# A change to a kernel

A Trainium2 kernel in raw Bass for eight cores. Each change is traced through the code before it is run; then its result is given, and at the end why.

## The inputs

The reference program's inputs, by name, type and shape, before any split over the cores:

~~~text
r_num_features: float32 [2048, 13]
r_cat_features: int32 [2048, 26]
L0_rec_W_num: float32 [13, 64]
L0_rec_b_num: float32 [13, 64]
L0_rec_cat_tables: float32 [26, 1250, 64]
L0_rec_W_Q: float32 [3, 64, 64]
L0_rec_W_K: float32 [3, 64, 64]
L0_rec_W_V: float32 [3, 64, 64]
L0_rec_W_O: float32 [3, 64, 64]
L0_rec_W_Res: float32 [3, 64, 64]
L0_rec_W_final: float32 [1, 2496]
L0_rec_b_final: float32 [1]
~~~

## The kernel

This version passes the check below.

~~~python
from contextlib import ExitStack
import concourse.bass as bass
from concourse import mybir
F32 = mybir.dt.float32
I32 = mybir.dt.int32
U32 = mybir.dt.uint32
ALU = mybir.AluOpType
ACT = mybir.ActivationFunctionType
AX = mybir.AxisListType.X
B, NUM_NUM, NUM_CAT, VOCAB = 2048, 13, 26, 1250
E, L, H = 64, 3, 2
F = NUM_NUM + NUM_CAT
D = E // H
SCALE = float(D) ** -0.5
P = 128
CORES = 8
PER_CORE = B // CORES
J = 3
T = 2
G = 2
TOK = J * F
HALF = P // G
QROWS = HALF + F
GROUP = T * J
GROUPS = -(-PER_CORE // GROUP)
CHUNKS = -(-GROUPS // G)
NT = G * T
COLS = CHUNKS * NT
CAT_ROWS = J * NUM_CAT
NUM_ROWS = J * NUM_NUM
MAIN_GROUP = 2 * CAT_ROWS // 3
REST_GROUP = CAT_ROWS - MAIN_GROUP
WIDE = G * MAIN_GROUP
RESTS = 2 * G
assert RESTS * REST_GROUP == WIDE and CHUNKS % 2 == 0
PAIRS = CHUNKS // 2
PARTS, ROWS = 1, GROUPS * J
ZROWS = CHUNKS * J
AHEAD, PAST = 3, 4
STEPS = range(-AHEAD, CHUNKS + PAST)
def groups_in(c):
    return min(G, GROUPS - c * G)
def rows_in(c):
    return HALF * (groups_in(c) - 1) + F
def recsys_attention(nc, num, cat, tables, w_key, w_val, wres_t, w_fin, b_fin, out):
    with ExitStack() as ctx:
        def sb(name, shape, dt=F32):
            return ctx.enter_context(nc.sbuf_tensor(name, shape, dt))
        def bank(name):
            return ctx.enter_context(nc.psum_tensor(name, [P, 512], F32))
        def sem(name):
            return ctx.enter_context(nc.semaphore(name))
        def each_layer(name, layers=L):
            return [sem(f"{name}{n}") for n in range(layers)]
        key_in = sb("key_in", [E, L, T + 1, E])
        wk_sb, wq_sb = key_in[:, :, 0:T, :], key_in[:, :, T, :]
        val_in = sb("val_in", [E, L, T + 1, E])
        wv_sb, wo_sb = val_in[:, :, 0:T, :], val_in[:, :, T, :]
        key_w = sb("key_w", [P, L, H, E])
        val_w = sb("val_w", [P, L - 1, H, E])
        res_w = sb("res_w", [P, L - 1, E])
        fin_in = sb("fin_in", [E, F + T * E])
        fin_w, wres_sb = fin_in[:, 0:F], fin_in[:, F:]
        mixed_w = sb("mixed_w", [E, H, T, E])
        out_w = sb("out_w", [P, H, F])
        skip_w = sb("skip_w", [P, F])
        fin_b = sb("fin_b", [ZROWS, 1])
        ident = sb("ident", [P, P])
        same = sb("same", [P, J])
        halves = sb("halves", [P, T])
        pairs = sb("pairs", [QROWS, G])
        cat_sb = sb("cat_sb", [CAT_ROWS, COLS + 1], I32)
        cat_all = sb("cat_all", [CAT_ROWS, COLS + 1])
        cat_f, base_f = cat_all[:, 0:COLS], cat_all[:, COLS:]
        neg_f = sb("neg_f", [CAT_ROWS, COLS])
        row_f = sb("row_f", [CAT_ROWS, COLS])
        main_f, main_neg = [sb(name, [WIDE, CHUNKS * T]) for name in ("main_f", "main_neg")]
        main_base = sb("main_base", [WIDE, 1])
        row_main = sb("row_main", [WIDE, CHUNKS, T], U32)
        row_rest = sb("row_rest", [WIDE, PAIRS, T], U32)
        slide = sb("slide", [CAT_ROWS, 2 * MAIN_GROUP + WIDE])
        slide_rest = sb("slide_rest", [CAT_ROWS, 2 * MAIN_GROUP + WIDE])
        num_in = sb("num_in", [G * NUM_ROWS, CHUNKS * T + 2 * E])
        num_sb, num_w, num_b = num_in[:, 0:CHUNKS * T], num_in[:, CHUNKS * T:CHUNKS * T + E], num_in[:, CHUNKS * T + E:]
        tok_main = sb("tok_main", [WIDE, CHUNKS, T, E])
        tok_rest = sb("tok_rest", [WIDE, PAIRS, T, E])
        tok_num = sb("tok_num", [G * NUM_ROWS, 2, T, E])
        tok_mul = sb("tok_mul", [G * NUM_ROWS, T, E])
        x = [sb(f"x{n}", [P, 2, G, TOK]) for n in range(L)]
        keys = [sb(f"keys{n}", [P, G, J, H, F]) for n in range(L)]
        vals = [sb(f"vals{n}", [TOK, T, G, H, E]) for n in range(L - 1)]
        probs = [[sb(f"probs{n}", [QROWS, T, H, J, F])] for n in range(L - 1)]
        probs.append([sb(f"probs{L - 1}_{k}", [QROWS, T, H, J, F]) for k in range(2)])
        top = [sb(f"top{n}", [QROWS, T, H, J]) for n in range(L)]
        den = [sb(f"den{n}", [QROWS, T, H, J]) for n in range(L)]
        inv = [sb(f"inv{n}", [QROWS, T, H, J]) for n in range(L)]
        mix = [sb(f"mix{n}", [TOK, T * H, J, G, F]) for n in range(L - 1)]
        worth = sb("worth", [QROWS, T, H, J, F])
        gain = sb("gain", [QROWS, T, H, J, F])
        skip = sb("skip", [P, G, J, F])
        num_h = sb("num_h", [QROWS, T, H, J])
        part_h = sb("part_h", [QROWS, T, H, J])
        partial = sb("partial", [QROWS, T, CHUNKS, J])
        partial_skip = sb("partial_skip", [P, G, CHUNKS, J])
        z, size, ez, y = [sb(name, [ZROWS, G, T]) for name in ("z", "size", "ez", "y")]
        ps_key, ps_x = bank("ps_key"), bank("ps_x")
        ps_ty = ctx.enter_context(nc.psum_tensor("ps_ty", [P, G, 512], F32))
        ps_y = ps_ty[:, 1, :]
        ps_s = ctx.enter_context(nc.psum_tensor("ps_s", [P, T, 512], F32))
        ps_val = ctx.enter_context(nc.psum_tensor("ps_val", [P, T, 512], F32))
        kq_loaded = sem("kq_loaded")
        vo_loaded = sem("vo_loaded")
        res_loaded = sem("res_loaded")
        num_loaded = sem("num_loaded")
        fin_loaded = sem("fin_loaded")
        cat_loaded = sem("cat_loaded")
        blank = sem("blank")
        masks_made = sem("masks_made")
        key_prod = sem("key_prod")
        val_prod = sem("val_prod")
        out_prod = sem("out_prod")
        mixed_kept = sem("mixed_kept")
        key_kept = sem("key_kept")
        val_kept = sem("val_kept")
        out_kept = sem("out_kept")
        idx_step = sem("idx_step")
        slides_made = sem("slides_made")
        main_placed = sem("main_placed")
        rest_placed = sem("rest_placed")
        main_step = sem("main_step")
        rest_idx = sem("rest_idx")
        zeroed = sem("zeroed")
        mul_done = sem("mul_done")
        num_ready = sem("num_ready")
        main_in = [sem(f"main_in{k}") for k in range(4)]
        rest_in = [sem(f"rest_in{k}") for k in range(2)]
        x_turned = sem("x_turned")
        x_ready = each_layer("x_ready")
        key_done = each_layer("key_done")
        key_ready = each_layer("key_ready")
        val_done = each_layer("val_done")
        val_ready = each_layer("val_ready")
        s_done = each_layer("s_done")
        top_ready = each_layer("top_ready")
        sub_ready = each_layer("sub_ready")
        exp_ready = each_layer("exp_ready")
        den_ready = each_layer("den_ready")
        inv_ready = each_layer("inv_ready")
        p_ready = each_layer("p_ready", L - 1)
        r_done = each_layer("r_done", L - 1)
        t_done = each_layer("t_done", L - 1)
        mix_ready = each_layer("mix_ready", L - 1)
        y_done = each_layer("y_done", L - 1)
        gain_ready = sem("gain_ready")
        skip_ready = sem("skip_ready")
        skip_summed = sem("skip_summed")
        num_done = sem("num_done")
        part_done = sem("part_done")
        fin_done = sem("fin_done")
        z_done = sem("z_done")
        e_done = sem("e_done")
        y_step = sem("y_step")
        written = sem("written")
        tab_rows = tables.rearrange("c v e -> (c v) e")
        TURNED = G * TOK + G * TOK % 2
        TILES = ((0, HALF), (HALF, TOK))
        last_l = L - 1
        MAIN_IDX_MADE = 4
        def chunks_at(i):
            return [i - lag if 0 <= i - lag < CHUNKS else None for lag in range(-AHEAD, PAST + 1)]
        def tokens_of(n, c):
            return x[n][:, c % 2, 0:groups_in(c)].rearrange("p g x -> p (g x)")
        def probs_of(n, c):
            return probs[n][c % len(probs[n])]
        def token_cols(c):
            return slice(c % 2 * G * TOK, (c % 2 + 1) * G * TOK)
        with nc.Block() as block:
            @block.sync
            def _(sp):
                sp.dma_start(cat_sb[:], cat).then_inc(cat_loaded, 16)
                sp.dma_start(val_in[:], w_val).then_inc(vo_loaded, 16)
                sp.dma_start(fin_in[:], w_fin).then_inc(fin_loaded, 16)
                for t in range(T):
                    sp.dma_start(res_w[E * t:E * (t + 1)], wres_t.rearrange("l i o -> i l o")).then_inc(res_loaded, 16)
                sp.wait_ge(y_step, 6)
                for g in range(G):
                    n = CHUNKS - (g >= groups_in(CHUNKS - 1))
                    sp.dma_start(out[0:GROUPS * J].rearrange("(s j) t -> s j t", j=J)[g:g + G * (n - 1) + 1:G],
                                 y[0:n * J, g, :]).then_inc(written, 16)
                sp.wait_ge(written, 16 * G)
            @block.gpsimd
            def _(pool):
                def gather_main(c, t):
                    if c >= 4:
                        pool.wait_ge(x_turned, c - 3)
                    pool.indirect_dma_start(
                        out=tok_main[:, c, t, :], out_offset=None, in_=tab_rows,
                        in_offset=bass.IndirectOffsetOnAxis(ap=row_main[:, c, t:t + 1], axis=0),
                    ).then_inc(main_in[c % 4], 16)
                def gather_rest(m, t):
                    if m >= 2:
                        pool.wait_ge(x_turned, 2 * m - 3)
                    pool.indirect_dma_start(
                        out=tok_rest[:, m, t, :], out_offset=None, in_=tab_rows,
                        in_offset=bass.IndirectOffsetOnAxis(ap=row_rest[:, m, t:t + 1], axis=0),
                    ).then_inc(rest_in[m % 2], 16)
                def gather_next(i, k):
                    m, odd = (i + 3) // 2, (i + 3) % 2
                    if 1 <= m < PAIRS:
                        if odd == 0:
                            if k < 2:
                                gather_main(2 * m, k)
                            else:
                                gather_rest(m, 0)
                        elif k == 0:
                            gather_rest(m, 1)
                        else:
                            gather_main(2 * m + 1, k - 1)
                def multiply_numbers(c):
                    if c:
                        pool.wait_ge(num_ready, c)
                    nc.gpsimd.tensor_tensor(
                        tok_mul[:], num_w.unsqueeze(1).to_broadcast([G * NUM_ROWS, T, E]),
                        num_sb[:, c * T:(c + 1) * T].unsqueeze(2).to_broadcast([G * NUM_ROWS, T, E]),
                        ALU.mult).then_inc(mul_done, 1)
                def add_bias(c):
                    pool.wait_ge(mul_done, c + 1)
                    if c >= 2:
                        pool.wait_ge(x_turned, c - 1)
                    nc.gpsimd.tensor_tensor(tok_num[:, c % 2], tok_mul[:],
                                            num_b.unsqueeze(1).to_broadcast([G * NUM_ROWS, T, E]), ALU.add).then_inc(num_ready, 1)
                def multiply_skip(c):
                    pool.wait_ge(x_ready[last_l], c + 1)
                    if c:
                        pool.wait_ge(skip_summed, c)
                    ng = groups_in(c)
                    nc.gpsimd.tensor_tensor(skip[:, 0:ng].rearrange("p g j f -> p (g j) f"),
                                            x[last_l][:, c % 2, 0:ng].rearrange("p g (j f) -> p (g j) f", j=J),
                                            skip_w[:].unsqueeze(1).to_broadcast([P, ng * J, F]), ALU.mult).then_inc(skip_ready, 1)
                def multiply_worth(c):
                    pool.wait_ge(val_ready[last_l], c + 1)
                    pool.wait_ge(exp_ready[last_l], c + 1)
                    if c:
                        pool.wait_ge(num_done, c)
                    rows = rows_in(c)
                    nc.gpsimd.tensor_tensor(gain[0:rows].rearrange("p t h j k -> p (t h j k)"),
                                            probs_of(last_l, c)[0:rows].rearrange("p t h j k -> p (t h j k)"),
                                            worth[0:rows].rearrange("p t h j k -> p (t h j k)"), ALU.mult).then_inc(gain_ready, 1)
                nc.gpsimd.memset(slide[:], 0.0).then_inc(slides_made, 1)
                pool.wait_ge(slides_made, 1)
                nc.gpsimd.affine_select(out=slide[:], in_=slide[:], compare_op=ALU.not_equal, fill=1.0, base=-MAIN_GROUP,
                                        pattern=[[1, 2 * MAIN_GROUP + WIDE]], channel_multiplier=-1).then_inc(slides_made, 1)
                pool.wait_ge(slides_made, 2)
                nc.gpsimd.affine_select(out=slide_rest[:], in_=slide[:], compare_op=ALU.is_ge, fill=0.0, base=-MAIN_GROUP,
                                        pattern=[[0, 2 * MAIN_GROUP + WIDE]], channel_multiplier=1).then_inc(slides_made, 1)
                nc.gpsimd.memset(ident[:], 0.0)
                nc.gpsimd.memset(same[:], 1.0).then_inc(blank, 1)
                pool.wait_ge(blank, 1)
                nc.gpsimd.affine_select(out=ident[:], in_=ident[:], compare_op=ALU.not_equal, fill=1.0, base=0,
                                        pattern=[[-1, P]], channel_multiplier=1)
                nc.gpsimd.affine_select(out=same[:], in_=same[:], compare_op=ALU.is_ge, fill=0.0, base=0,
                                        pattern=[[-F, J]], channel_multiplier=1).then_inc(blank, 1)
                pool.wait_ge(blank, 2)
                nc.gpsimd.affine_select(out=same[:], in_=same[:], compare_op=ALU.is_ge, fill=0.0, base=F - 1,
                                        pattern=[[F, J]], channel_multiplier=-1).then_inc(masks_made, 1)
                pool.wait_ge(main_step, MAIN_IDX_MADE)
                for t in range(T):
                    gather_main(0, t)
                pool.wait_ge(rest_idx, 1)
                for t in range(T):
                    gather_rest(0, t)
                pool.wait_ge(num_loaded, 16)
                multiply_numbers(0)
                add_bias(0)
                for t in range(T):
                    gather_main(1, t)
                for i in STEPS:
                    ahead3, ahead2, ahead1, this, past1, past2, past3, past4 = chunks_at(i)
                    gather_next(i, 0)
                    if ahead2:
                        multiply_numbers(ahead2)
                        add_bias(ahead2)
                    if past2 is not None:
                        multiply_skip(past2)
                    gather_next(i, 1)
                    if past3 is not None:
                        multiply_worth(past3)
                    gather_next(i, 2)
                for k in range(4):
                    pool.wait_ge(main_in[k], 16 * T * len(range(k, CHUNKS, 4)))
                for k in range(2):
                    pool.wait_ge(rest_in[k], 16 * T * len(range(k, PAIRS, 2)))
            @block.tensor
            def _(pe):
                def turn(c):
                    ng, m = groups_in(c), c // 2
                    x = ps_x[:, token_cols(c)].rearrange("p (g x) -> p g x", g=G)
                    pe.wait_ge(main_in[c % 4], 16 * T * (c // 4 + 1))
                    if c % 2 == 0:
                        pe.wait_ge(rest_in[m % 2], 16 * T * (m // 2 + 1))
                    pe.wait_ge(num_ready, c + 1)
                    if c:
                        pe.wait_ge(x_ready[0], c)
                    nc.tensor.transpose(x[:, :, 0:MAIN_GROUP], tok_main[:, c].rearrange("p t e -> p (t e)"), ident[0:WIDE, 0:WIDE])
                    if c % 2 == 0:
                        nc.tensor.transpose(ps_x[:, 0:RESTS * TOK].rearrange("p (n x) -> p n x", n=RESTS)[:, :, MAIN_GROUP:CAT_ROWS],
                                            tok_rest[:, m].rearrange("p t e -> p (t e)"), ident[0:WIDE, 0:WIDE])
                    rows = ng * NUM_ROWS
                    nc.tensor.transpose(x[:, 0:ng, CAT_ROWS:TOK], tok_num[0:rows, c % 2].rearrange("p t e -> p (t e)"),
                                        ident[0:rows, 0:rows]).then_inc(x_turned, 1)
                def project_keys(n, c):
                    for h in range(H):
                        for t in range(T):
                            half = slice(E * t, E * (t + 1))
                            last = nc.tensor.matmul(ps_key[half, h * G * TOK:h * G * TOK + groups_in(c) * TOK],
                                                    key_w[half, n, h, :], tokens_of(n, c)[half],
                                                    start=True, stop=True, skip_group_check=True)
                    last.then_inc(key_done[n], 1)
                def project_values(n, c):
                    for g in range(groups_in(c)):
                        for t in range(T):
                            half = slice(E * t, E * (t + 1))
                            for first, end in TILES:
                                last = nc.tensor.matmul(ps_val[first:end, t, g * H * E:(g + 1) * H * E], x[n][half, c % 2, g, first:end],
                                                        val_w[half, n, :, :].rearrange("p h e -> p (h e)"),
                                                        start=True, stop=True, skip_group_check=True)
                    last.then_inc(val_done[n], 1)
                def project_worth(c):
                    for h in range(H):
                        for g in range(groups_in(c)):
                            for t in range(T):
                                half = slice(E * t, E * (t + 1))
                                last = nc.tensor.matmul(ps_val[HALF * g:HALF * g + F, t, h * TOK:(h + 1) * TOK], out_w[half, h, :],
                                                        x[last_l][half, c % 2, g, :], start=True, stop=True, skip_group_check=True)
                    last.then_inc(val_done[last_l], 1)
                def turn_probs(n, c):
                    for t in range(T):
                        for h in range(H):
                            k = TURNED + (t * H + h) * F
                            for g in range(groups_in(c)):
                                rows = slice(HALF * g, HALF * g + F)
                                for first, end in TILES:
                                    last = nc.tensor.matmul(ps_ty[first:end, g, k:k + F],
                                                            probs[n][0][rows, t, h, :, :].rearrange("p j k -> p (j k)")[:, first:end],
                                                            ident[rows, rows], start=(g == 0), stop=True, skip_group_check=True)
                    last.then_inc(t_done[n], 1)
                def score(n, c):
                    for j in range(J):
                        for g in range(groups_in(c)):
                            for t in range(T):
                                half = slice(E * t, E * (t + 1))
                                to = ps_s[HALF * g:HALF * g + F, t, 0:H * TOK].rearrange("p (h j k) -> p h j k", h=H, j=J)
                                last = nc.tensor.matmul(to[:, :, j, :],
                                                        x[n][half, c % 2, g, j * F:(j + 1) * F],
                                                        keys[n][half, g, j, :, :],
                                                        start=True, stop=True, skip_group_check=True)
                    last.then_inc(s_done[n], 1)
                def skip_into(n, c):
                    for t in range(T):
                        half = slice(E * t, E * (t + 1))
                        last = nc.tensor.matmul(ps_y[half, 0:groups_in(c) * TOK], res_w[half, n, :], tokens_of(n, c)[half],
                                                start=True, stop=False, skip_group_check=True)
                    last.then_inc(r_done[n], 1)
                def mix_values(n, c):
                    for g in range(groups_in(c)):
                        for h in range(H):
                            for t in range(T):
                                last = nc.tensor.matmul(ps_y[E * t:E * (t + 1), g * TOK:(g + 1) * TOK], vals[n][:, t, g, h, :],
                                                        mix[n][:, t * H + h, :, g, :],
                                                        start=False, stop=(h == H - 1), skip_group_check=True)
                    last.then_inc(y_done[n], 1)
                def wait(s, count):
                    if count > 0:
                        pe.wait_ge(s, count)
                pe.wait_ge(idx_step, 1)
                pe.wait_ge(slides_made, 2)
                for of, to in ((cat_all[0:MAIN_GROUP, 0:COLS].rearrange("p (c g t) -> p g c t", g=G, t=T), ps_x[0:WIDE, 0:CHUNKS * T]),
                               (base_f[0:MAIN_GROUP].unsqueeze(1).to_broadcast([MAIN_GROUP, G, 1]), ps_s[0:WIDE, 1, 0:1])):
                    for g in range(G):
                        first = MAIN_GROUP * (1 - g)
                        last = nc.tensor.matmul(to, slide[0:MAIN_GROUP, first:first + WIDE], of[:, g],
                                                start=(g == 0), stop=(g == G - 1), skip_group_check=True)
                    last.then_inc(main_placed, 1)
                pe.wait_ge(kq_loaded, 16)
                for h, ps in enumerate((ps_key, ps_ty[:, 0, :])):
                    rows = slice(D * h, D * (h + 1))
                    for n in range(L):
                        last = nc.tensor.matmul(ps[:, n * E:(n + 1) * E], wk_sb[rows, n, :, :].rearrange("o t i -> o (t i)"),
                                                wq_sb[rows, n, :], start=True, stop=True, skip_group_check=True)
                    last.then_inc(key_prod, 1)
                pe.wait_ge(idx_step, 5)
                pe.wait_ge(slides_made, 3)
                for k in range(RESTS):
                    first = 2 * MAIN_GROUP - k * REST_GROUP
                    last = nc.tensor.matmul(ps_y[0:WIDE, 0:PAIRS * T], slide_rest[:, first:first + WIDE],
                                            row_f[:].rearrange("p (m k t) -> p k m t", k=RESTS, t=T)[:, k],
                                            start=(k == 0), stop=(k == RESTS - 1), skip_group_check=True)
                last.then_inc(rest_placed, 1)
                pe.wait_ge(vo_loaded, 16)
                for h in range(H):
                    ps = ps_val[:, h, :]
                    rows = slice(D * h, D * (h + 1))
                    for n in range(L - 1):
                        nc.tensor.matmul(ps[:, n * E:(n + 1) * E], wv_sb[rows, n, :, :].rearrange("o t i -> o (t i)"),
                                         wo_sb[rows, n, :], start=True, stop=True, skip_group_check=True)
                    nc.tensor.matmul(ps[0:E, (L - 1) * E:L * E], wo_sb[rows, L - 1, :], wv_sb[rows, L - 1, 0, :],
                                     start=True, stop=True, skip_group_check=True).then_inc(val_prod, 1)
                pe.wait_ge(masks_made, 1)
                pe.wait_ge(main_step, MAIN_IDX_MADE)
                turn(0)
                pe.wait_ge(fin_loaded, 16 * 2)
                pe.wait_ge(mixed_kept, 1)
                for h in range(H):
                    nc.tensor.matmul(ps_s[:, 0, h * F:(h + 1) * F], mixed_w[:, h, :, :].rearrange("e t i -> e (t i)"), fin_w,
                                     start=True, stop=True, skip_group_check=True)
                nc.tensor.matmul(ps_s[:, 0, H * F:(H + 1) * F], wres_sb, fin_w,
                                 start=True, stop=True, skip_group_check=True).then_inc(out_prod, 1)
                keys_taken, values_taken, turned_taken, y_taken = (key_kept, H), (mixed_kept, 1), (rest_idx, 1), (rest_idx, 1)
                scores_taken = (out_kept, 1)
                for i in STEPS:
                    ahead3, ahead2, ahead1, this, past1, past2, past3, past4 = chunks_at(i)
                    if past3 is not None:
                        pe.wait_ge(out_kept, 1)
                        wait(*values_taken)
                        project_worth(past3)
                        values_taken = (val_ready[last_l], past3 + 1)
                    if past2 is not None:
                        wait(*y_taken)
                        pe.wait_ge(x_ready[1], past2 + 1)
                        skip_into(1, past2)
                        y_taken = (x_ready[2], past2 + 1)
                    if this is not None:
                        pe.wait_ge(x_ready[0], this + 1)
                        pe.wait_ge(key_ready[0], this + 1)
                        wait(*scores_taken)
                        score(0, this)
                        scores_taken = (sub_ready[0], this + 1)
                    if past2 is not None:
                        wait(*turned_taken)
                        pe.wait_ge(p_ready[1], past2 + 1)
                        pe.wait_ge(r_done[1], past2 + 1)
                        turn_probs(1, past2)
                        turned_taken = (mix_ready[1], past2 + 1)
                    if this is not None:
                        wait(*values_taken)
                        project_values(0, this)
                        values_taken = (val_ready[0], this + 1)
                    if past1 is not None:
                        wait(*keys_taken)
                        pe.wait_ge(x_ready[1], past1 + 1)
                        project_keys(1, past1)
                        keys_taken = (key_ready[1], past1 + 1)
                    if ahead1:
                        turn(ahead1)
                    if past2 is not None:
                        pe.wait_ge(val_ready[1], past2 + 1)
                        pe.wait_ge(mix_ready[1], past2 + 1)
                        mix_values(1, past2)
                    if past1 is not None:
                        pe.wait_ge(x_ready[1], past1 + 1)
                        pe.wait_ge(key_ready[1], past1 + 1)
                        wait(*scores_taken)
                        score(1, past1)
                        scores_taken = (sub_ready[1], past1 + 1)
                    if this is not None:
                        pe.wait_ge(res_loaded, 16 * T)
                        wait(*y_taken)
                        pe.wait_ge(x_ready[0], this + 1)
                        skip_into(0, this)
                        y_taken = (x_ready[1], this + 1)
                    if past2 is not None:
                        wait(*keys_taken)
                        pe.wait_ge(x_ready[2], past2 + 1)
                        project_keys(2, past2)
                        keys_taken = (key_ready[2], past2 + 1)
                    if this is not None:
                        wait(*turned_taken)
                        pe.wait_ge(p_ready[0], this + 1)
                        pe.wait_ge(r_done[0], this + 1)
                        turn_probs(0, this)
                        turned_taken = (mix_ready[0], this + 1)
                    if past1 is not None:
                        wait(*values_taken)
                        project_values(1, past1)
                        values_taken = (val_ready[1], past1 + 1)
                    if ahead1 is not None:
                        wait(*keys_taken)
                        pe.wait_ge(x_ready[0], ahead1 + 1)
                        project_keys(0, ahead1)
                        keys_taken = (key_ready[0], ahead1 + 1)
                    if past2 is not None:
                        pe.wait_ge(x_ready[2], past2 + 1)
                        pe.wait_ge(key_ready[2], past2 + 1)
                        wait(*scores_taken)
                        score(2, past2)
                        scores_taken = (sub_ready[2], past2 + 1)
                    if this is not None:
                        pe.wait_ge(val_ready[0], this + 1)
                        pe.wait_ge(mix_ready[0], this + 1)
                        mix_values(0, this)
                pe.wait_ge(fin_done, CHUNKS)
                pe.wait_ge(skip_summed, CHUNKS)
                pe.wait_ge(x_ready[0], CHUNKS)
                ps_z = ps_x[0:ZROWS, 0:G * T].rearrange("p (g t) -> p g t", g=G)
                for t in range(T):
                    nc.tensor.matmul(ps_z[:, :, t], partial[:, t, :, :].rearrange("p s j -> p (s j)"), pairs[:],
                                     start=(t == 0), stop=False, skip_group_check=True)
                for g in range(G):
                    last = nc.tensor.matmul(ps_z[:, g, :], partial_skip[:, g, :, :].rearrange("p s j -> p (s j)"), halves[:],
                                            start=False, stop=True, skip_group_check=True)
                last.then_inc(z_done, 1)
            @block.scalar
            def _(act):
                def copy(to, of):
                    return nc.scalar.activation(to, of, ACT.Copy)
                def take_x(c):
                    ng = groups_in(c)
                    act.wait_ge(x_turned, c + 1)
                    copy(x[0][:, c % 2, 0:ng].rearrange("p g (j f) -> p g j f", j=J),
                         ps_x[:, token_cols(c)].rearrange("p (g f j) -> p g j f", g=G, j=J)[:, 0:ng]).then_inc(x_ready[0], 1)
                def take_y(n, c):
                    act.wait_ge(y_done[n], c + 1)
                    if n + 1 == last_l and c >= 2:
                        act.wait_ge(skip_ready, c - 1)
                    copy(tokens_of(n + 1, c), ps_y[:, 0:groups_in(c) * TOK]).then_inc(x_ready[n + 1], 1)
                def take_keys(n, c):
                    ng = groups_in(c)
                    act.wait_ge(key_done[n], c + 1)
                    copy(keys[n][:, 0:ng].rearrange("p g j h k -> p h (g j) k"),
                         ps_key[:, 0:H * G * TOK].rearrange("p (h n k) -> p h n k", h=H, k=F)[:, :, 0:ng * J]).then_inc(key_ready[n], 1)
                def take_values(n, c):
                    ng = groups_in(c)
                    act.wait_ge(val_done[n], c + 1)
                    copy(vals[n][:, :, 0:ng].rearrange("p t g h e -> p t (g h e)"), ps_val[0:TOK, :, 0:ng * H * E]).then_inc(val_ready[n], 1)
                def take_worth(c):
                    rows = rows_in(c)
                    act.wait_ge(val_done[last_l], c + 1)
                    if c:
                        act.wait_ge(gain_ready, c)
                    copy(worth[0:rows].rearrange("p t h j k -> p t (h j k)"), ps_val[0:rows, :, 0:H * TOK]).then_inc(val_ready[last_l], 1)
                def spread(n, c, js=range(J)):
                    act.wait_ge(t_done[n], c + 1)
                    for j in js:
                        last = nc.scalar.activation(mix[n][:, :, j, 0:groups_in(c), :].rearrange("p n g q -> p g n q"),
                                                    ps_ty[0:TOK, 0:groups_in(c), TURNED:TURNED + T * H * F].rearrange("p g (n q) -> p g n q", q=F),
                                                    ACT.Copy, scale=same[0:TOK, j:j + 1])
                    if j == J - 1:
                        last.then_inc(mix_ready[n], 1)
                def exponentials(n, c):
                    rows = rows_in(c)
                    act.wait_ge(sub_ready[n], c + 1)
                    nc.scalar.activation(probs_of(n, c)[0:rows], probs_of(n, c)[0:rows], ACT.Exp, scale=SCALE).then_inc(exp_ready[n], 1)
                act.dma_start(key_in[:], w_key).then_inc(kq_loaded, 16)
                act.dma_start(num_in[:], num).then_inc(num_loaded, 16)
                act.dma_start(fin_b[:], b_fin[0:ZROWS]).then_inc(fin_loaded, 16)
                act.wait_ge(masks_made, 1)
                take_x(0)
                for i in STEPS:
                    ahead3, ahead2, ahead1, this, past1, past2, past3, past4 = chunks_at(i)
                    if past1 is not None:
                        take_y(0, past1)
                    if past3 is not None:
                        take_worth(past3)
                        exponentials(2, past3)
                    if past2 is not None:
                        spread(1, past2)
                    if this is not None:
                        exponentials(0, this)
                    if past1 is not None:
                        take_keys(1, past1)
                    if past2 is not None:
                        take_y(1, past2)
                    if this is not None:
                        take_values(0, this)
                    if ahead1:
                        take_x(ahead1)
                    if past2 is not None:
                        take_keys(2, past2)
                    if this is not None:
                        spread(0, this, (0,))
                    if past1 is not None:
                        exponentials(1, past1)
                    if this is not None:
                        spread(0, this, range(1, J))
                    if past1 is not None:
                        take_values(1, past1)
                    if ahead1 is not None:
                        take_keys(0, ahead1)
                act.wait_ge(y_step, 2)
                nc.scalar.activation(ez[:], size[:], ACT.Exp, scale=-1.0).then_inc(e_done, 1)
            @block.vector
            def _(dve):
                def sums(n, c):
                    rows = rows_in(c)
                    dve.wait_ge(exp_ready[n], c + 1)
                    nc.vector.tensor_reduce(den[n][0:rows].rearrange("p t h j -> p (t h j)"),
                                            probs_of(n, c)[0:rows].rearrange("p t h j k -> p (t h j) k"), AX, ALU.add).then_inc(den_ready[n], 1)
                def invert(n, c):
                    rows = rows_in(c)
                    dve.wait_ge(den_ready[n], c + 1)
                    nc.vector.reciprocal(inv[n][0:rows], den[n][0:rows]).then_inc(inv_ready[n], 1)
                def probabilities(n, c):
                    rows = rows_in(c)
                    dve.wait_ge(inv_ready[n], c + 1)
                    whole = probs[n][0][0:rows].rearrange("p t h j k -> p (t h j) k")
                    nc.vector.tensor_tensor(whole, whole,
                                            inv[n][0:rows].rearrange("p t h j -> p (t h j)").unsqueeze(2).to_broadcast([rows, T * H * J, F]),
                                            ALU.mult).then_inc(p_ready[n], 1)
                def maxima(n, c):
                    rows = rows_in(c)
                    dve.wait_ge(s_done[n], c + 1)
                    nc.vector.tensor_reduce(top[n][0:rows].rearrange("p t h j -> p t (h j)"),
                                            ps_s[0:rows, :, 0:J * H * F].rearrange("p t (r k) -> p t r k", k=F),
                                            AX, ALU.max).then_inc(top_ready[n], 1)
                def subtract(n, c):
                    rows = rows_in(c)
                    dve.wait_ge(top_ready[n], c + 1)
                    nc.vector.tensor_tensor(probs_of(n, c)[0:rows].rearrange("p t h j k -> p t (h j) k"),
                                            ps_s[0:rows, :, 0:J * H * F].rearrange("p t (r k) -> p t r k", k=F),
                                            top[n][0:rows].rearrange("p t h j -> p t (h j)").unsqueeze(3).to_broadcast([rows, T, H * J, F]),
                                            ALU.subtract).then_inc(sub_ready[n], 1)
                def skip_logits(c):
                    ng = groups_in(c)
                    dve.wait_ge(skip_ready, c + 1)
                    nc.vector.tensor_reduce(partial_skip[:, 0:ng, c, :], skip[:, 0:ng], AX, ALU.add).then_inc(skip_summed, 1)
                def head_logits(c):
                    rows = rows_in(c)
                    dve.wait_ge(gain_ready, c + 1)
                    nc.vector.tensor_reduce(num_h[0:rows].rearrange("p t h j -> p (t h j)"),
                                            gain[0:rows].rearrange("p t h j k -> p (t h j) k"), AX, ALU.add).then_inc(num_done, 1)
                def head_means(c):
                    rows = rows_in(c)
                    dve.wait_ge(inv_ready[last_l], c + 1)
                    dve.wait_ge(num_done, c + 1)
                    nc.vector.tensor_tensor(part_h[0:rows], num_h[0:rows], inv[last_l][0:rows], ALU.mult).then_inc(part_done, 1)
                def add_heads(c):
                    rows = rows_in(c)
                    dve.wait_ge(part_done, c + 1)
                    nc.vector.tensor_tensor(partial[0:rows, :, c, :], part_h[0:rows, :, 0, :], part_h[0:rows, :, 1, :],
                                            ALU.add).then_inc(fin_done, 1)
                dve.wait_ge(cat_loaded, 16)
                nc.vector.tensor_copy(cat_all[:], cat_sb[:]).then_inc(idx_step, 1)
                dve.wait_ge(main_placed, 1)
                ps_main = ps_x[0:WIDE, 0:CHUNKS * T]
                nc.vector.tensor_scalar(main_neg[:], ps_main, 0.0, float(VOCAB), ALU.is_lt, ALU.mult).then_inc(main_step, 1)
                dve.wait_ge(main_step, 1)
                nc.vector.tensor_tensor(main_f[:], ps_main, main_neg[:], ALU.add).then_inc(main_step, 1)
                dve.wait_ge(main_placed, 2)
                nc.vector.tensor_copy(main_base[:], ps_s[0:WIDE, 1, 0:1])
                dve.wait_ge(main_step, 2)
                nc.vector.tensor_scalar(main_f[:], main_f[:], 0.0, float(VOCAB - 1), ALU.max, ALU.min).then_inc(main_step, 1)
                dve.wait_ge(main_step, 3)
                nc.vector.tensor_scalar(row_main[:].rearrange("p c t -> p (c t)"), main_f[:], main_base[:, 0:1], None, ALU.add).then_inc(main_step, 1)
                nc.vector.tensor_scalar(neg_f[:], cat_f, 0.0, float(VOCAB), ALU.is_lt, ALU.mult).then_inc(idx_step, 1)
                dve.wait_ge(idx_step, 2)
                nc.vector.tensor_tensor(neg_f[:], cat_f, neg_f[:], ALU.add).then_inc(idx_step, 1)
                dve.wait_ge(idx_step, 3)
                nc.vector.tensor_scalar(row_f[:], neg_f[:], 0.0, float(VOCAB - 1), ALU.max, ALU.min).then_inc(idx_step, 1)
                dve.wait_ge(idx_step, 4)
                nc.vector.tensor_scalar(row_f[:], row_f[:], base_f, None, ALU.add).then_inc(idx_step, 1)
                for a in (halves, pairs, partial, partial_skip, ps_s):
                    last = nc.vector.memset(a[:], 0.0)
                last.then_inc(zeroed, 1)
                dve.wait_ge(rest_placed, 1)
                nc.vector.tensor_copy(row_rest[:].rearrange("p m t -> p (m t)"), ps_y[0:WIDE, 0:PAIRS * T]).then_inc(rest_idx, 1)
                dve.wait_ge(zeroed, 1)
                for t in range(T):
                    nc.vector.memset(halves[E * t:E * (t + 1), t:t + 1], 1.0)
                for g in range(G):
                    nc.vector.memset(pairs[HALF * g:HALF * g + F, g:g + 1], 1.0)
                for h, ps in enumerate((ps_key, ps_ty[:, 0, :])):
                    dve.wait_ge(key_prod, h + 1)
                    for t in range(T):
                        half = slice(E * t, E * (t + 1))
                        last = nc.vector.tensor_copy(key_w[half, :, h, :], ps[half, 0:L * E].rearrange("p (n x) -> p n x", n=L))
                    last.then_inc(key_kept, 1)
                for h in range(H):
                    dve.wait_ge(val_prod, h + 1)
                    last = nc.vector.tensor_copy(val_w[:, :, h, :], ps_val[:, h, 0:(L - 1) * E].rearrange("p (n x) -> p n x", n=L - 1))
                last.then_inc(val_kept, 1)
                for h in range(H):
                    last = nc.vector.tensor_copy(mixed_w[:, h, :, :], ps_val[0:E, h, (L - 1) * E:L * E].unsqueeze(1).to_broadcast([E, T, E]))
                last.then_inc(mixed_kept, 1)
                dve.wait_ge(out_prod, 1)
                nc.vector.tensor_copy(out_w[:].rearrange("p h f -> p (h f)"), ps_s[:, 0, 0:H * F])
                nc.vector.tensor_copy(skip_w[:], ps_s[:, 0, H * F:(H + 1) * F]).then_inc(out_kept, 1)
                for i in STEPS:
                    ahead3, ahead2, ahead1, this, past1, past2, past3, past4 = chunks_at(i)
                    if this is not None:
                        maxima(0, this)
                        subtract(0, this)
                    if past4 is not None:
                        head_logits(past4)
                        head_means(past4)
                        add_heads(past4)
                    if this is not None:
                        sums(0, this)
                        invert(0, this)
                        probabilities(0, this)
                    if past1 is not None:
                        maxima(1, past1)
                        subtract(1, past1)
                    if past3 is not None:
                        sums(2, past3)
                        invert(2, past3)
                    if past2 is not None:
                        skip_logits(past2)
                    if past1 is not None:
                        sums(1, past1)
                        invert(1, past1)
                        probabilities(1, past1)
                    if past2 is not None:
                        maxima(2, past2)
                        subtract(2, past2)
                dve.wait_ge(fin_loaded, 16 * 2)
                dve.wait_ge(z_done, 1)
                nc.vector.tensor_scalar(z[:].rearrange("p g t -> p (g t)"), ps_x[0:ZROWS, 0:G * T], fin_b[:, 0:1], None, ALU.add).then_inc(y_step, 1)
                dve.wait_ge(y_step, 1)
                nc.vector.scalar_tensor_tensor(out=size[:], in0=z[:], scalar=-1.0, in1=z[:], op0=ALU.mult, op1=ALU.max).then_inc(y_step, 1)
                dve.wait_ge(e_done, 1)
                nc.vector.tensor_scalar(y[:], ez[:], 1.0, None, ALU.add).then_inc(y_step, 1)
                nc.vector.scalar_tensor_tensor(out=z[:], in0=z[:], scalar=0.0, in1=ez[:], op0=ALU.is_ge,
                                               op1=ALU.max).then_inc(y_step, 1)
                dve.wait_ge(y_step, 3)
                nc.vector.reciprocal(size[:], y[:]).then_inc(y_step, 1)
                dve.wait_ge(y_step, 5)
                nc.vector.tensor_tensor(y[:], z[:], size[:], ALU.mult).then_inc(y_step, 1)
def kernel(**inputs):
    import numpy as np
    import concourse.bacc as bacc
    from concourse.bass_utils import run_bass_kernel_spmd as run
    a = {k.removeprefix("L0_rec_"): np.asarray(v) for k, v in inputs.items()}
    order = np.minimum(np.arange(COLS * J), PER_CORE - 1)
    def by_category(x):
        return np.ascontiguousarray(x[order].reshape(COLS, J, NUM_CAT).transpose(2, 1, 0).reshape(CAT_ROWS, COLS))
    def by_number(x):
        return np.ascontiguousarray(x[order].reshape(CHUNKS, G, T, J, NUM_NUM).transpose(1, 4, 3, 0, 2).reshape(G * NUM_ROWS, CHUNKS * T))
    fin = a["W_final"].reshape(F, E)
    shared = {
        "tables": a["cat_tables"],
        "w_key": np.stack([a["W_K"]] * T + [a["W_Q"]]).transpose(2, 1, 0, 3),
        "w_val": np.stack([a["W_V"]] * T + [a["W_O"].transpose(0, 2, 1)]).transpose(2, 1, 0, 3),
        "wres_t": a["W_Res"][:L - 1].transpose(0, 2, 1),
        "w_fin": np.concatenate([fin[NUM_NUM:].T, fin[:NUM_NUM].T] + [a["W_Res"][L - 1]] * T, axis=1),
        "b_fin": np.repeat(a["b_final"][None], ROWS, axis=0),
    }
    shared = {k: np.ascontiguousarray(v) for k, v in shared.items()}
    base = np.repeat(np.arange(NUM_CAT, dtype=np.int32) * VOCAB, J)[:, None]
    num_weights = np.concatenate([np.repeat(a[name], J, axis=0) for name in ("W_num", "b_num")], axis=1)
    num_weights = np.concatenate([num_weights] * G)
    cores = []
    for c in range(CORES):
        mine = slice(c * PER_CORE, (c + 1) * PER_CORE)
        cores.append({"num": np.concatenate([by_number(a["r_num_features"][mine]), num_weights], axis=1),
                      "cat": np.concatenate([by_category(a["r_cat_features"][mine]), base], axis=1)} | shared)
    nc = bacc.Bacc("TRN2", target_bir_lowering=False, num_devices=CORES)
    args = [nc.dram_tensor(f"in_{name}", x.shape, mybir.dt.from_np(x.dtype), kind="ExternalInput").ap() for name, x in cores[0].items()]
    args.append(nc.dram_tensor("out_y", (ROWS, PARTS * T), F32, kind="ExternalOutput").ap())
    recsys_attention(nc, *args)
    r = run(nc, [{f"in_{k}": v for k, v in x.items()} for x in cores], core_ids=list(range(CORES)))
    def in_order(y):
        rows = np.asarray(y).reshape(ROWS, PARTS, T).transpose(1, 0, 2).reshape(-1, T)[:GROUPS * J]
        return rows.reshape(GROUPS, J, T).transpose(0, 2, 1).reshape(-1)[:PER_CORE]
    return np.ascontiguousarray(np.concatenate([in_order(x["out_y"]) for x in r.results]))
~~~

## The check

Each version is built for the chip and then run in the instruction-level simulator with its race detector on. The run must end, and the outputs must be finite and agree with the reference within bounds. A version can fail by a data race, a semaphore race, a deadlock, NaN or inf, wrong values, a read of memory that it has not written, or a refusal by the build. The simulator fills memory that was never written with NaN and refuses most reads of bytes that still belong to an earlier tile.

## Change 1, to the kernel above

~~~diff
--- before.py
+++ after.py
@@ -276,15 +276,21 @@
                     gather_main(1, t)
                 for i in STEPS:
                     ahead3, ahead2, ahead1, this, past1, past2, past3, past4 = chunks_at(i)
+                    if this is not None:
+                        pool.wait_ge(val_done[0], this + 1)
                     gather_next(i, 0)
                     if ahead2:
                         multiply_numbers(ahead2)
                         add_bias(ahead2)
+                    if past1 is not None:
+                        pool.wait_ge(s_done[1], past1 + 1)
+                    gather_next(i, 1)
                     if past2 is not None:
                         multiply_skip(past2)
-                    gather_next(i, 1)
                     if past3 is not None:
                         multiply_worth(past3)
+                    if past2 is not None:
+                        pool.wait_ge(s_done[2], past2 + 1)
                     gather_next(i, 2)
                 for k in range(4):
                     pool.wait_ge(main_in[k], 16 * T * len(range(k, CHUNKS, 4)))
@@ -483,17 +489,17 @@
                         wait(*values_taken)
                         project_values(1, past1)
                         values_taken = (val_ready[1], past1 + 1)
+                    if past2 is not None:
+                        pe.wait_ge(x_ready[2], past2 + 1)
+                        pe.wait_ge(key_ready[2], past2 + 1)
+                        wait(*scores_taken)
+                        score(2, past2)
+                        scores_taken = (sub_ready[2], past2 + 1)
                     if ahead1 is not None:
                         wait(*keys_taken)
                         pe.wait_ge(x_ready[0], ahead1 + 1)
                         project_keys(0, ahead1)
                         keys_taken = (key_ready[0], ahead1 + 1)
-                    if past2 is not None:
-                        pe.wait_ge(x_ready[2], past2 + 1)
-                        pe.wait_ge(key_ready[2], past2 + 1)
-                        wait(*scores_taken)
-                        score(2, past2)
-                        scores_taken = (sub_ready[2], past2 + 1)
                     if this is not None:
                         pe.wait_ge(val_ready[0], this + 1)
                         pe.wait_ge(mix_ready[0], this + 1)
@@ -568,21 +574,18 @@
                         exponentials(0, this)
                     if past1 is not None:
                         take_keys(1, past1)
-                    if past2 is not None:
-                        take_y(1, past2)
-                    if this is not None:
-                        take_values(0, this)
                     if ahead1:
                         take_x(ahead1)
                     if past2 is not None:
+                        take_y(1, past2)
+                    if this is not None:
+                        take_values(0, this)
+                    if past2 is not None:
                         take_keys(2, past2)
                     if this is not None:
-                        spread(0, this, (0,))
+                        spread(0, this)
                     if past1 is not None:
                         exponentials(1, past1)
-                    if this is not None:
-                        spread(0, this, range(1, J))
-                    if past1 is not None:
                         take_values(1, past1)
                     if ahead1 is not None:
                         take_keys(0, ahead1)
@@ -691,27 +694,30 @@
                         subtract(0, this)
                     if past4 is not None:
                         head_logits(past4)
+                    if past3 is not None:
+                        sums(2, past3)
+                    if past4 is not None:
                         head_means(past4)
-                        add_heads(past4)
                     if this is not None:
                         sums(0, this)
+                    if past3 is not None:
+                        invert(2, past3)
+                    if this is not None:
                         invert(0, this)
                         probabilities(0, this)
                     if past1 is not None:
                         maxima(1, past1)
                         subtract(1, past1)
-                    if past3 is not None:
-                        sums(2, past3)
-                        invert(2, past3)
+                    if past4 is not None:
+                        add_heads(past4)
                     if past2 is not None:
                         skip_logits(past2)
+                        maxima(2, past2)
+                        subtract(2, past2)
                     if past1 is not None:
                         sums(1, past1)
                         invert(1, past1)
                         probabilities(1, past1)
-                    if past2 is not None:
-                        maxima(2, past2)
-                        subtract(2, past2)
                 dve.wait_ge(fin_loaded, 16 * 2)
                 dve.wait_ge(z_done, 1)
                 nc.vector.tensor_scalar(z[:].rearrange("p g t -> p (g t)"), ps_x[0:ZROWS, 0:G * T], fin_b[:, 0:1], None, ALU.add).then_inc(y_step, 1)
~~~

### Trace

1. The diff, hunk by hunk.
- GpSimd: new waits on `val_done[0]`, `s_done[1]` and `s_done[2]`; `gather_next(i, 1)` goes before `multiply_skip`.
- TensorE: `score(2, past2)` (bank pair `ps_s`) goes before `project_keys(0, ahead1)` (`ps_key`).
- ScalarE: `take_x(ahead1)` goes before `take_y(1, past2)`; `spread(0, this)` is no longer split around `exponentials(1, past1)`.
- VectorE: `sums(2)` goes before `head_means`, `invert(2)` before `invert(0)`, `add_heads` after `subtract(1)`, `maxima(2)`/`subtract(2)` before `sums(1)`.
- No tensor, shape or increment changes. GROUPS = 43, CHUNKS = 22, and i runs from -3 to 25.

2. Can GpSimd's top wait, `pool.wait_ge(val_done[0], this + 1)`, close a cycle? At i = 0 it needs `project_values(0, 0)`, after `score(0, 0)`, which needs keys and x of chunk 0 and `out_kept`. Chunks 0 and 1 were gathered and `add_bias(0)` done before the loop; `add_bias(1)` runs at i = -1 since `ahead2` is 1. `turn(1)` at i = 0 therefore needs nothing behind this wait. At i = 10, `turn(11)` needs `num_ready` 12, made by `add_bias(11)` in GpSimd's iteration 9, and chunk 11's gathers from iteration 8. No cycle.

3. Does the `s_done[1]` wait starve anything? At i = 10 it needs `score(1, 9)`, which waits for `sub_ready[0]` 11 and `key_ready[1]` 10. VectorE's `subtract(0, 10)` comes first in its iteration. Behind the wait lies `multiply_skip(8)`, needed by `skip_logits(8)`, placed after `subtract(1, 9)`. `score(1, 9)` does not need that result, so it closes.

4. Does the `s_done[2]` wait? `score(2, 8)` needs `sub_ready[1]` 10, `key_ready[2]` 9 and `x_ready[2]` 9. `subtract(1, 9)` precedes `skip_logits(8)`. Before it, `head_logits(6)` needs `gain_ready` 7, issued by `multiply_worth(6)` in GpSimd's iteration 9, ahead of that iteration's last wait. `multiply_worth(7)` at i = 10 needs `num_done` 7 from `head_logits(6)`, also early. Open.

5. VectorE now holds `sums(1, 9)` behind `maxima(2, 8)`. Does `score(2, 8)` need `p_ready[1]` 10? TensorE uses that only in iteration 11's `turn_probs(1, 9)`. Before `score(2, 8)` come `turn_probs(0, 10)`, needing `p_ready[0]` 11, made earlier, and `project_values(1, 9)`, needing `val_ready[0]` 11. ScalarE gives that before `spread(0, 10)`. Had the old `project_keys(0)` position mattered, its wait is only `key_ready[2]` 9, which `score(2, 8)` shares.

6. ScalarE: `take_x(11)` waits for `x_turned` 12; `turn(11)` precedes `mix_values(1, 8)` on TensorE and needs `x_ready[0]` 11, from the previous iteration. `spread(0, 10)` waits for `t_done[0]` 11, whose predecessors need `take_y(1, 8)` and `take_keys(2, 8)`, both ahead. `exponentials(1, 9)` after it delays no step on that path. No deadlock.

7. Overwrites. `take_x(11)` writes the x[0] slot of chunk 9; its readers sit before `turn(11)`, and matmuls complete in program order by the Trainium skill's TensorE page. `take_keys(0, 11)` follows `key_done[0]`, after `score(0, 10)`. `subtract(2, 8)` rewrites probs slot 0 of chunk 6; `head_logits(6)` waited for its `gain_ready`. `subtract(1, 9)` follows `s_done[1]` 10, after `turn_probs(1, 8)`.

8. Does `invert(2, 7)` overwrite `inv[2]` under `head_means(6)`? The `part_done` wait that used to stand between moved with `add_heads`. The access is a read, then a write, both on VectorE, with `sums(0, 10)` between. The Trainium skill's PSUM page calls the VectorE queue strict FIFO, and its VectorE page starts the next op after the pipe empties; the warned hazard is read-after-write. The value is right: `head_means(6)` reads before `invert(2, 7)` writes. `den[2]`'s earlier write was met by `invert`'s wait. `num_h` is rewritten only after `add_heads` waited.

9. Banks. `spread(0, 10)` reads both `ps_ty` banks; TensorE meanwhile writes `ps_val`, `ps_s` and `ps_key`, and `mix_values` waits for `mix_ready[0]`. Early `take_x` reads `ps_x`, whose next write waits for `x_ready[0]`. `score(2)` waits for `sub_ready[1]`, the next `score(0)` for `sub_ready[2]`.

10. Semaphores and ends. The newly waited counts rise only on TensorE. Gather order per `main_in`/`rest_in` is unchanged. At i = 25 only `past4` = 21 remains: `head_logits`, `head_means`, `add_heads` run with 39 rows, and `fin_done` reaches 22.

11. No fault was found. The riskiest access is `invert(2)` writing `inv[2]` after `head_means`, closed by VectorE's in-order queue. The forecast is a pass.

Verdict before the run: it passes the check (chance of passing: 87 in 100).

### Result

The version failed with a data race.

~~~text
RaceCondition: Single-core race (core 0)
WRITE(inv2) without proper synchronization with prior op READ(inv2) which is DVE instruction #78, but this WRITE is only synchronized with DVE instructions through #77.
Prior Instruction I-5157 : DVE TensorTensor wait:S[num_done]>=1 out=[dt.float32@part_h_set:[[12, 103], [1, 12]]] in=[dt.float32@num_h_set:[[12, 103], [1, 12]], dt.float32@inv2_set:[[12, 103], [1, 12]]] op=AluOpType.mult  update:S[part_done]++1
Current Instruction I-5161 : DVE Reciprocal wait:S[den_ready2]>=2 out=[dt.float32@inv2_set:[[12, 103], [1, 12]]] in=[dt.float32@den2_set:[[12, 103], [1, 12]]]  update:S[inv_ready2]++1
~~~

## Trying a fix

The message pairs a read of `inv2` by DVE instruction #78, I-5157, with a write by I-5161. The read is `head_means(0)`, which updates `part_done`; the write is `invert(2, 1)`, which waits for `den_ready2` 2. At i = 4 VectorE now issues `head_logits(0)`, `sums(2, 1)`, `head_means(0)`, `sums(0, 4)`, `invert(2, 1)`. The count 2 comes from `sums(2, 1)`, #77, so that wait does not cover #78. Formerly `add_heads(0)` waited for `part_done` 1 before `invert(2, 1)`; moving it after `subtract(1, past1)` set off the race. Step 8 of the trace saw the pair but accepted queue order instead of a wait. A repair must make each later inversion wait for the preceding `part_done`. Placing that wait in `invert` keeps the new order. `den`, `num_h` and `part_h` retain intervening waits.

~~~diff
--- before.py
+++ after.py
@@ -602,4 +602,6 @@
                     rows = rows_in(c)
                     dve.wait_ge(den_ready[n], c + 1)
+                    if n == last_l and c:
+                        dve.wait_ge(part_done, c)
                     nc.vector.reciprocal(inv[n][0:rows], den[n][0:rows]).then_inc(inv_ready[n], 1)
                 def probabilities(n, c):
~~~

`head_means(c - 1)` raises `part_done` to c and stands before `invert(2, c)` in every iteration, so the wait covers the read and cannot deadlock. The next increment comes from `head_means(c)`, issued after the wait. The last inversion, chunk 21, needs count 21 from chunk 20, at i = 24. No space or semaphore is added. The remaining risk is a second fault among the reordered instructions, but the recounted waits cover their buffers. Chance of passing: 90 in 100.

The patched version passed the check.

The run confirms that the wait on `part_done` removes the reported race and that no other shows. It cures the fault by a real ordering edge; the patched version was not run on a chip. It gives up the freedom of `invert(2, past3)` to start before `head_means(past4)` completes, and keeps the change's order. The forecast's "in every iteration" is too wide: `invert(2, 0)` has no `head_means` before it, and skips the wait. The move of `add_heads` did not set off the race alone, and the wait is not the only repair: with `sums(2, past3)` left after `head_means(past4)`, the `den_ready` wait in `invert(2, past3)` would cover the read.

## Why change 1 failed

The rule behind the message: on VectorE, a later write needs a wait or an explicit drain that covers the earlier read. Before the change, the `part_done` wait in `add_heads` did so, and so did the `den_ready` wait in `invert(2)`, because `sums(2)` stood after `head_means`. The change moved `add_heads` behind `invert(2)` and `sums(2)` ahead of `head_means`. It also moved `invert(2)` ahead of the `den_ready[0]` wait in `invert(0)`, so no wait in between covered the read.

On a chip the write likely does no harm: the skill's PSUM page calls the VectorE queue strict FIFO, and a whole reduction lies between. The VectorE page's measured same-engine hazard is a read after a write. Not run on a chip.

The trace in hindsight. Step 8 went wrong. It found the exact pair and saw that "the `part_done` wait that used to stand between moved with `add_heads`", then closed the question with "The value is right". It took in-order issue for the ordering that the race detector demands. The code gave a hint: in its main loop VectorE waits on its own semaphores before it reads what it has just written, and does not rely on queue order.

The same step's "`den[2]`'s earlier write was met by `invert`'s wait" is true of the write and the read that follows it, but it leaves out the overwrite. `sums(2)` rewriting `den[2]` after the previous `invert(2)` is covered by waits such as `probabilities(0)` on `inv_ready[0]`, signalled after that `invert(2)`. The patched version leaves this as it was and passes.

Step 5 is wrong that the wait of `project_keys(0)` "is only `key_ready[2]` 9": it also waits for `x_ready[0]` 12. This is harmless, since `take_x(11)` stands ahead of `take_keys(2, 8)` on ScalarE. Step 6 has a harmless slip: nothing ahead of `turn_probs(0, 10)` on TensorE needs `take_keys(2, 8)`, since `key_ready[2]` 9 is first awaited at `score(2, 8)`, behind it; `project_keys(2, 8)` needs `take_keys(1, 9)`, which is also ahead of `spread(0, 10)`, so its conclusion stands. Step 11 rested the pass on the faulty closure.

To carry over. When a reorder changes what stands around a read and a later overwrite by compute instructions of the same engine, check that the overwriting instruction still follows, or itself carries, a wait that covers that read, such as one whose count was raised by that reader or a later compute instruction of its engine, or that it follows an explicit drain; for such a pair queue order alone does not satisfy this race detector.
